# A change to a kernel

A Trainium2 kernel in raw Bass. Each change is traced through the code before it is run; then its result is given, and at the end why.

## The inputs

From the reference program:

~~~python
kernel_name = 'mk_macaron_d1_jaxref_r8_f244ec'
_drawn_inputs = setup_inputs
def setup_inputs(seed: int=0):
    np.random.seed(seed)
    _w = jnp.asarray
    def _L0_attn_setup():
        import jax, jax.numpy as jnp
        import numpy as np
        B, T, D, P, ALPHA, PR = (4, 512, 128, 64, 4, 64)
        key = jax.random.key(seed)
        ks = jax.random.split(key, 9)
        g = lambda k, shape, scale: jax.random.normal(k, shape, jnp.float32) * scale
        return {'x': jax.random.normal(ks[0], (B, T, D), jnp.float32), 'W_toP': g(ks[1], (D, P), D ** (-0.5)), 'W_U': g(ks[2], (D, P, ALPHA), D ** (-0.5)), 'W_F': g(ks[3], (D, P), D ** (-0.5)), 'W_V': g(ks[4], (P, ALPHA), 1.0), 'W_lam': g(ks[5], (P, PR), P ** (-0.5)), 'B_mat': g(ks[6], (P, PR), P ** (-0.5)), 'C_mat': g(ks[7], (PR, P), PR ** (-0.5)), 'W_fromP': g(ks[8], (P, D), P ** (-0.5))}
    _L0_attn_in = _L0_attn_setup()
    def _L0_ffn_setup():
        import jax, jax.numpy as jnp
        import numpy as np
        HIDDEN = 128
        NUM_EXPERTS = 8
        TOP_K = 2
        B, S = (2, 256)
        key = jax.random.key(seed)
        k1, k2, k3, k4, k5 = jax.random.split(key, 5)
        d, dff, E = (HIDDEN, 4 * HIDDEN, NUM_EXPERTS)
        x = jax.random.normal(k1, (B, S, d), dtype=jnp.float32)
        W1 = jax.random.normal(k2, (E, d, dff), dtype=jnp.float32) * (1.0 / np.sqrt(d))
        b1 = jax.random.normal(k3, (E, dff), dtype=jnp.float32) * 0.01
        W2 = jax.random.normal(k4, (E, dff, d), dtype=jnp.float32) * (1.0 / np.sqrt(dff))
        b2 = jax.random.normal(k5, (E, d), dtype=jnp.float32) * 0.01
        return {'x': x, 'W1': W1, 'b1': b1, 'W2': W2, 'b2': b2}
    _L0_ffn_in = _L0_ffn_setup()
    _d = {'L0_attn_x': _L0_attn_in['x'], 'L0_attn_W_toP': _L0_attn_in['W_toP'], 'L0_attn_W_U': _L0_attn_in['W_U'], 'L0_attn_W_F': _L0_attn_in['W_F'], 'L0_attn_W_V': _L0_attn_in['W_V'], 'L0_attn_W_lam': _L0_attn_in['W_lam'], 'L0_attn_B_mat': _L0_attn_in['B_mat'], 'L0_attn_C_mat': _L0_attn_in['C_mat'], 'L0_attn_W_fromP': _L0_attn_in['W_fromP'], 'L0_ffn_W1': _L0_ffn_in['W1'], 'L0_ffn_b1': _L0_ffn_in['b1'], 'L0_ffn_W2': _L0_ffn_in['W2'], 'L0_ffn_b2': _L0_ffn_in['b2']}
    _x0 = _d['L0_attn_x']
    _d['L0_attn_x'] = jax.random.normal(jax.random.fold_in(jax.random.key(seed), 1), (16, 512, 128), dtype=_x0.dtype)
    del _x0
    return _d
def setup_inputs(seed=0):
    import zlib
    import numpy as np
    out = dict(_drawn_inputs(seed))
    spreads = {}
    factors = {'L0_ffn_b1': 8.0, 'L0_ffn_b2': 8.0}
    for name, (base, spread) in spreads.items():
        noise = np.random.default_rng([zlib.crc32(name.encode()), seed]).standard_normal(out[name].shape)
        drawn = base * np.exp(spread * noise) if base else spread * noise
        out[name] = jnp.asarray(drawn.astype(out[name].dtype))
    for name, factor in factors.items():
        out[name] = (out[name] * factor).astype(out[name].dtype)
    return out
~~~

## The kernel

This version passes the check below. Parts that the changes do not touch are left out, as marked.

~~~python
from contextlib import ExitStack
import concourse.bass as bass
from concourse import mybir
F32, F16, I32 = mybir.dt.float32, mybir.dt.float16, mybir.dt.int32
ALU = mybir.AluOpType
ACT = mybir.ActivationFunctionType
AX = mybir.AxisListType
PE_E, ACT_E, DVE_E = mybir.EngineType.PE, mybir.EngineType.Activation, mybir.EngineType.DVE
P = 128
EPS = 1e-5
def macaron_kernel(nc, x, W_toP, W_U, W_F, W_V, W_lam, B_mat, C_mat, W_fromP, W1, b1, W2, b2, out):
    B, T, D = x.shape
    E, _, DFF = W1.shape
    R = W_lam.shape[1]
    NA = W_U.shape[2]
    N = B * T
    NT = N // P
    FT = 256
    SUB = FT // P
    NJ = N // FT + E - 1
# ... lines 21 to 27 stand in the diff
    GRP = 16
    WS = CH * 2 * P
    assert D == P and T == 4 * P and N // 2 >= 2048 and NJ % 2 == 1 and XC * P == 2 * T
    x_t = x.rearrange("b (t p) d -> p (b t) d", p=P)
    with ExitStack() as ctx:
        def sb(name, shape, dt=F32):
            return ctx.enter_context(nc.sbuf_tensor(name, shape, dt))
        def sem(name):
            return ctx.enter_context(nc.semaphore(name))
        rows = nc.dram_tensor("rows", [N + 1, RW], F32, kind="Internal").ap()
        x1d = nc.dram_tensor("x1d", [N, D], F32, kind="Internal").ap()
        rows_t = rows[1:N + 1, :].rearrange("(t p) d -> p t d", p=P)
        x1_t = x1d.rearrange("(t p) d -> p t d", p=P)
        ps = ctx.enter_context(nc.psum_tensor("ps", [P, 8, 512], F32))
        H = [ps[:, 2 * e:2 * e + 2, :].rearrange("p a (b n) -> p (a b) n", n=FT) for e in range(2)]
        Y = [ps[:, 4 + k, :].rearrange("p (s n) -> p s n", s=SUB) for k in range(2)]
        XTP = ps[:, 6, 0:FT]
        X = sb("X", [P, NT, RW])
        bn = sb("bn", [P, NT, 6])
        w1s = sb("w1s", [P, E, WS], F16)
        w2s = sb("w2s", [P, E, CH, 2 * P], F16)
        w1r = sb("w1r", [P, E, DFF])
        w2r = sb("w2r", [P, E, CH, D])
        b1r = sb("b1r", [E * CH, P])
        b1t = sb("b1t", [P, E * CH])
        b2r = sb("b2r", [P, E, D])
        b2t = sb("b2t", [P, E, D])
# ... lines 55 to 61 stand in the diff
        ident = sb("ident", [P, P])
        ones = sb("ones", [P, P])
        ones16 = sb("ones16", [P, P], F16)
        upper16 = sb("upper16", [P, P], F16)
        ones_row = sb("ones_row", [P, E * NT], F16)
        iota_i = sb("iota_i", [P, P], I32)
        iota_f = sb("iota_f", [P, P])
        iota_h = sb("iota_h", [P, P], F16)
        tokid_i = sb("tokid_i", [P, NT // GRP, GRP], I32)
        tokid = sb("tokid", [P, NT], F16)
        goff = sb("goff", [P, NT // GRP])
        jstart_i = sb("jstart_i", [P, NJ + 1], I32)
        jstart = sb("jstart", [P, NJ + 1])
        cls_s = sb("cls_s", [P, NT])
        r_i = sb("r_i", [P, NT], I32)
# ... lines 77 to 84 left out
        n8_i = sb("n8_i", [P, E], I32)
# ... lines 86 to 88 left out
        a_f = sb("a_f", [P, NT])
        b_h = sb("b_h", [P, NT], F16)
        a_h = sb("a_h", [P, NT], F16)
        a_i = sb("a_i", [P, NT], I32)
        b_i = sb("b_i", [P, NT], I32)
# ... lines 94 to 106 stand in the diff
        l_v = sb("l_v", [P, NT])
# ... lines 108 to 121 stand in the diff
        wt = sb("wt", [P, R])
        wtT = sb("wtT", [R, P])
        wf = sb("wf", [P, R])
        bm = sb("bm", [R, R])
        cm = sb("cm", [R, R])
# ... lines 127 to 135 left out
        XN = [pool2[:, k * XC * D:(k + 1) * XC * D].rearrange("p (t d) -> p t d", d=D) for k in range(2)]
        XT = [pool2[:, (2 + k) * XC * D:(3 + k) * XC * D].rearrange("p (h t) -> p h t", h=2) for k in range(2)]
        FG = pool1[:, 0:T]
        UU, LAM, SS = ([pool1[:, (1 + 2 * i + k) * T:(2 + 2 * i + k) * T] for k in range(2)] for i in range(3))
# ... lines 140 to 143 left out
        zero_row = sem("zero_row")
# ... lines 145 to 155 left out
        stats_ready = sem("stats_ready")
        oh_ready = sem("oh_ready")
        rank_ready = sem("rank_ready")
        sel_ready = sem("sel_ready")
        perm_ready = sem("perm_ready")
# ... lines 161 to 181 stand in the diff
        mev = sem("mev")
        mu = sem("mu")
        mfg = sem("mfg")
        muu = sem("muu")
        mlam = sem("mlam")
        msig = sem("msig")
        mscan = sem("mscan")
# ... lines 189 to 214 stand in the diff
        def _(sp):
            for c in range(2):
                sp.dma_start(X[:, c * XC:(c + 1) * XC, 0:D], x_t[:, c * XC:(c + 1) * XC, :]).then_inc(x_in[c], 16)
            sp.dma_start(w1r[:], W1.rearrange("e d f -> d e f")).then_inc(w_in[0], 16)
            for c in range(2, 5):
                sp.dma_start(X[:, c * XC:(c + 1) * XC, 0:D], x_t[:, c * XC:(c + 1) * XC, :]).then_inc(x_in[c], 16)
            sp.dma_start(w2r[:], W2.rearrange("e (c p) d -> p e c d", p=P)).then_inc(w_in[2], 16)
            for c in range(5, NX):
                sp.dma_start(X[:, c * XC:(c + 1) * XC, 0:D], x_t[:, c * XC:(c + 1) * XC, :]).then_inc(x_in[c], 16)
            sp.dma_start(b1r[:], b1.rearrange("e (c p) -> (e c) p", p=P)).then_inc(w_in[1], 16)
            sp.dma_start(b2r[:], b2.rearrange("e d -> (e d)")[None, :].to_broadcast([P, E * D]).rearrange("p (e d) -> p e d", e=E)).then_inc(w_in[3], 16)
            sp.dma_start(wtop[:], W_toP).then_inc(a_in, 16)
            sp.dma_start(wu[:], W_U).then_inc(a_in, 16)
            sp.dma_start(wv[:], W_V.rearrange("p a -> (p a)")[None, :].to_broadcast([P, R * NA]).rearrange("p (r a) -> p r a", a=NA)).then_inc(a_in, 16)
            sp.dma_start(wf[:], W_F).then_inc(a_in, 16)
            sp.dma_start(bm[:], B_mat).then_inc(a_in, 16)
            sp.dma_start(cm[:], C_mat).then_inc(a_in, 16)
            sp.dma_start(wfp[:], W_fromP).then_inc(a_in, 16)
# ... lines 233 to 246 stand in the diff
                sp.wait_ge(stats_ready, 2 + g + 1)
# ... lines 248 to 255 stand in the diff
            nc.gpsimd.iota(tokid_i[:], [[0, NT // GRP], [P, GRP]], base=1, channel_multiplier=1)
            nc.gpsimd.iota(jstart_i[:], [[FT, NJ + 1]], base=0, channel_multiplier=0).then_inc(const_pool, 1)
            pool.wait_ge(const_dve, 2)
            nc.gpsimd.affine_select(out=ident[:], in_=ident[:], compare_op=ALU.is_equal, fill=0.0, base=0,
                                    pattern=[[-1, P]], channel_multiplier=1)
            nc.gpsimd.affine_select(out=upper16[:], in_=upper16[:], compare_op=ALU.is_gt, fill=0.0, base=0,
                                    pattern=[[1, P]], channel_multiplier=-1).then_inc(const_pool, 1)
            for r in range(2):
                dst = x1d if r == 0 else out.rearrange("b t d -> (b t) d")
# ... lines 265 to 307 stand in the diff
            act.wait_ge(w_in[2], 16)
# ... lines 309 to 348 stand in the diff
                if q >= 2:
                    act.wait_ge(mxt, q - 1)
                for u in range(XC):
                    t = q * XC + u
                    ins = nc.scalar.activation(XN[q % 2][:, u, :], X[:, t, 0:D], ACT.Identity,
                                               bias=nmr[:, t:t + 1], scale=X[:, t, D + 1:D + 2])
                ins.then_inc(mxn, 1)
# ... lines 356 to 381 left out
        def _(pe):
# ... lines 383 to 385 left out
            nc.tensor.transpose(ps[:, 7, 0:E * CH], b1r[:], ident[0:E * CH, 0:E * CH]).then_inc(misc_pe, 1)
# ... lines 387 to 394 left out
            nc.tensor.matmul(ps[:, 6, 0:3], ones[:], sq[:, 0:3], start=True, stop=True).then_inc(misc_pe, 1)
            def sort(r):
# ... lines 397 to 400 left out
                for t in range(NT):
                    if t % GRP == 0:
                        pe.wait_ge(sel_ready, r * (NT // GRP) + t // GRP + 1)
                    g = t // GRP
                    ins = nc.tensor.matmul(ps[:, 7, g * NB:(g + 1) * NB], onehot_b[:, t, :], onehot_a[:, t, :],
# ... lines 406 to 430 stand in the diff
                            nc.tensor.matmul(Y[tile.k][:, s, :], hhi[tile.k][e][:, c, tok], w,
                                             start=first, stop=False, skip_group_check=True)
                            ins = nc.tensor.matmul(Y[tile.k][:, s, 0:P], hlo[tile.k][e][:, c, tok], wh, start=False,
# ... lines 434 to 449 stand in the diff
                            pe.wait_ge(xlo_ready, tile.done())
                        for s in range(SUB):
# ... lines 452 to 464 stand in the diff
            def xpose(q):
                pe.wait_ge(mxn, q + 1)
                if q >= 1:
                    pe.wait_ge(mev, q)
                for u in range(XC):
                    ins = nc.tensor.transpose(ps[:, u // 4, (u % 4) * P:(u % 4 + 1) * P], XN[q % 2][:, u, :], ident[:])
                ins.then_inc(mxt, 1)
            def outp(q):
# ... lines 473 to 475 left out
                for h in range(2):
                    for u in range(4):
                        o = ps[:, 5 + h, u * P:(u + 1) * P]
                        nc.tensor.matmul(o, XT[q % 2][:, h, u * P:(u + 1) * P], m1[:], start=True, stop=False)
                        ins = nc.tensor.matmul(o, SS[q % 2][:, u * P:(u + 1) * P], m2[h][:], start=False, stop=True)
                ins.then_inc(mout, 1)
# ... lines 482 to 501 left out
        @block.vector
        def _(dve):
            v = nc.vector
            count = [0]
            def link(ins):
# ... lines 507 to 513 stand in the diff
            v.memset(ones[:], 1.0)
            v.memset(ones16[:], 1.0)
# ... lines 516 to 523 stand in the diff
            v.memset(goff[:, 0:1], 0.0).then_inc(const_dve, 1)
            dve.wait_ge(const_pool, 1)
            v.tensor_copy(iota_f[:], iota_i[:])
            v.tensor_copy(iota_h[:], iota_i[:])
            v.tensor_copy(jstart[:], jstart_i[:])
            link(v.tensor_copy(tokid[:], tokid_i[:].rearrange("p g t -> p (g t)")))
            def moments(t0, n):
# ... lines 531 to 533 left out
                v.tensor_tensor(a, me, mo, ALU.add)
                v.tensor_tensor(b, me, mo, ALU.subtract)
                link(v.tensor_tensor(c, qe, qo, ALU.add))
                v.tensor_scalar(X[:, s, D], a, 0.5, None, ALU.mult)
                link(v.scalar_tensor_tensor(out=w, in0=b, scalar=0.25, in1=b, op0=ALU.mult, op1=ALU.mult))
                link(v.scalar_tensor_tensor(out=b, in0=c, scalar=1.0 / D, in1=w, op0=ALU.mult, op1=ALU.add))
                link(v.tensor_scalar(w, b, EPS, None, ALU.add))
                link(v.tensor_scalar(yi, w.bitcast(I32), 1, None, ALU.arith_shift_right))
                link(v.tensor_scalar(yi, yi, -1.0, float(0x5F3759DF), ALU.mult, ALU.add))
                g = yi.bitcast(F32)
                for _ in range(4):
                    link(v.tensor_tensor(a, g, g, ALU.mult))
                    link(v.scalar_tensor_tensor(out=c, in0=a, scalar=-0.5, in1=w, op0=ALU.mult, op1=ALU.mult))
                    link(v.scalar_tensor_tensor(out=y, in0=c, scalar=1.5, in1=g, op0=ALU.add, op1=ALU.mult))
                    g = y
                v.tensor_copy(X[:, s, D + 1], y)
            def class_sum(t0, n):
                s = slice(t0, t0 + n)
                link(v.tensor_tensor(l_a[:, s], X[:, s, 0], X[:, s, 1], ALU.add))
                link(v.scalar_tensor_tensor(out=l_b[:, s], in0=X[:, s, D], scalar=-2.0, in1=l_a[:, s],
                                            op0=ALU.mult, op1=ALU.add))
                return v.tensor_tensor(cls_s[:, s], l_b[:, s], l_y[:, s], ALU.mult)
            for g in range(2):
                for c in range(g * NX // 2, (g + 1) * NX // 2):
                    dve.wait_ge(x_in[c], 16)
                    for t in range(c * XC, (c + 1) * XC):
                        ins = v.bn_stats(bn[:, t, :], X[:, t, 0:D])
                link(ins)
# ... lines 562 to 564 left out
            def sort(r):
# ... lines 566 to 569 left out
                v.scalar_tensor_tensor(out=l_a[:], in0=cls_s[:], scalar=0.0, in1=r_a[:], op0=ALU.is_ge, op1=ALU.mult)
                link(v.scalar_tensor_tensor(out=l_b[:], in0=cls_s[:], scalar=0.0, in1=r_b[:], op0=ALU.is_lt,
                                            op1=ALU.mult))
                link(v.tensor_tensor(r_a[:], r_f[:], l_a[:], ALU.subtract))
                link(v.tensor_tensor(r_i[:], r_a[:], l_b[:], ALU.add))
# ... lines 575 to 580 left out
                link(v.tensor_tensor_scan(cum[:], ones_row[:], ps[:, 1, :], 0.0, ALU.mult, ALU.add))
                cum3 = cum[:].rearrange("p (e t) -> p e t", e=E)
                posf = posv[:].rearrange("p e t -> p (e t)")
                v.tensor_tensor(posf, cum[:], ps[:, 0, :], ALU.add)
                link(v.tensor_copy(t8[:, 1:E + 1], cum3[:, :, NT - 1]))
                link(v.tensor_tensor(n8[:], t8[:, 1:E + 1], t8[:, 0:E], ALU.subtract))
                link(v.tensor_scalar(n8_i[:], n8[:], float(FT - 1), None, ALU.add))
                link(v.tensor_scalar(n8_i[:], n8_i[:], 8, 8, ALU.arith_shift_right, ALU.arith_shift_left))
                link(v.tensor_copy(n8[:], n8_i[:]))
                link(v.tensor_tensor_scan(pc[:, 1:E + 1], ones_row[:, 0:E], n8[:], 0.0, ALU.mult, ALU.add))
                link(v.tensor_tensor(sh8[:], pc[:, 0:E], t8[:, 0:E], ALU.subtract))
                link(v.tensor_tensor(posf, posf, ps[:, 1, :], ALU.subtract))
                link(v.tensor_tensor(posv[:], posv[:], sh8[:].rearrange("p (e a) -> p e a", a=1).to_broadcast([P, E, NT]),
                                     ALU.add))
                link(v.tensor_tensor(posv[:], posv[:], oh[:], ALU.mult))
                link(v.tensor_reduce(pos[:], posv[:].rearrange("p e t -> p t e"), AX.X, ALU.add))
# ... lines 597 to 601 left out
                for g in range(NT // GRP):
# ... lines 603 to 606 left out
                                         iota_h[:, None, 0:NB].to_broadcast([P, GRP, NB]), ALU.is_equal))
                    v.tensor_tensor(onehot_b[:, s, :], wide(b_h, P),
                                    iota_h[:, None, :].to_broadcast([P, GRP, P]), ALU.is_equal)
                    v.tensor_tensor(onehot_a[:, s, :], onehot_a[:, s, :], wide(tokid, NB),
# ... lines 611 to 625 stand in the diff
                link(v.tensor_tensor(gm[:], gm[:], goff[:].rearrange("p (g a) -> p g a", a=1).to_broadcast([P, NT // GRP, NB]),
                                     ALU.mult))
                link(v.tensor_tensor(gm[:], gm[:], gp, ALU.add))
# ... lines 629 to 635 stand in the diff
            link(v.tensor_tensor(wu[:], wu[:], wv[:], ALU.mult))
            link(v.tensor_reduce(wt[:], wu[:], AX.X, ALU.add))
            v.tensor_tensor(wt[:], wt[:], wtop[:], ALU.add).then_inc(att_dve, 1)
            dve.wait_ge(misc_pe, 2)
# ... lines 640 to 653 left out
            v.tensor_copy(scl[:, 0:3], ps[:, 6, 0:3])
            link(v.tensor_copy(b1t[:], ps[:, 7, 0:E * CH]))
            link(v.tensor_scalar(scl[:, 2:3], scl[:, 2:3], 4.0, None, ALU.mult))
            link(v.scalar_tensor_tensor(out=scl[:, 0:1], in0=scl[:, 0:1], scalar=4.0 * D, in1=scl[:, 2:3],
                                        op0=ALU.mult, op1=ALU.add))
            link(v.tensor_scalar(sbit[:, 0:2], scl[:, 0:2].bitcast(I32), 23, None, ALU.arith_shift_right))
            link(v.tensor_scalar(sbit[:, 0:2], sbit[:, 0:2], 60.0, None, ALU.max))
            link(v.tensor_scalar(sbit[:, 0:2], sbit[:, 0:2], -1.0, 156.0 + 254.0, ALU.mult, ALU.add))
            link(v.tensor_scalar(sbit[:, 0:2], sbit[:, 0:2], 1, None, ALU.arith_shift_right))
            link(v.tensor_tensor(sbit[:, 2:3], sbit[:, 0:1], sbit[:, 1:2], ALU.add))
            link(v.tensor_scalar(sbit[:, 2:3], sbit[:, 2:3], -1.0, 3.0 * 127.0 - 2.0, ALU.mult, ALU.add))
            link(v.tensor_scalar(scl_i[:, 0:3], sbit[:, 0:3], 23, None, ALU.arith_shift_left))
            link(v.tensor_copy(scl[:, 0:3], scl_i[:, 0:3].bitcast(F32)))
            v.tensor_scalar(b1t[:], b1t[:], scl[:, 0:1], None, ALU.mult).then_inc(scale_ready, 1)
            dve.wait_ge(w_in[3], 16)
            v.tensor_tensor(b2t[:, 0:E - 1, :], b2r[:, 0:E - 1, :], b2r[:, 1:E, :], ALU.add)
            link(v.tensor_tensor(b2t[:, E - 1, :], b2r[:, E - 1, :], b2r[:, 0, :], ALU.add))
            link(v.tensor_scalar(b2t[:], b2t[:], 0.25, None, ALU.mult))
            dve.wait_ge(w_hi, 1)
            v.scalar_tensor_tensor(out=w1s[:, :, DFF:2 * DFF], in0=w1r[:], scalar=scl[:, 0:1], in1=w1s[:, :, 0:DFF],
                                   op0=ALU.mult, op1=ALU.subtract).then_inc(w_split, 1)
            sort(0)
            dve.wait_ge(w_hi, 2)
# ... lines 677 to 725 stand in the diff
                    dve.wait_ge(x1_in[c], 16)
                    for t in range(c * XC, (c + 1) * XC):
                        ins = v.bn_stats(bn[:, t, :], X[:, t, 0:D])
                link(ins)
                moments(2 * g * XC, 2 * XC)
                s = slice(2 * g * XC, 2 * (g + 1) * XC)
                v.scalar_tensor_tensor(out=nmr[:, s], in0=X[:, s, D], scalar=-1.0, in1=l_y[:, s], op0=ALU.mult,
                                       op1=ALU.mult).then_inc(ln2_ready, 1)
            def add_out(q):
                dve.wait_ge(mout, q + 1)
                for h in range(2):
                    s = slice(q * XC + 4 * h, q * XC + 4 * h + 4)
                    ins = v.tensor_tensor(X[:, s, 0:D], X[:, s, 0:D],
                                          ps[:, 5 + h, :].rearrange("p (t d) -> p t d", d=D), ALU.add)
                ins.then_inc(mx2, 1)
                dve.wait_ge(mx2, q + 1)
                for t in range(q * XC, (q + 1) * XC):
                    ins = v.bn_stats(bn[:, t, :], X[:, t, 0:D])
                link(ins)
# ... lines 745 to 749 left out
            for q in range(NPAIR):
# ... lines 751 to 756 left out
                v.tensor_tensor_scan(SS[q % 2][:], LAM[q % 2][:], UU[q % 2][:], 0.0, ALU.mult,
                                     ALU.add).then_inc(mscan, 1)
# ... lines 759 to 765 left out
def kernel(**inputs):
    import numpy as _np
    import concourse.bacc as _bacc
    from concourse import mybir as _mybir
    from concourse.bass_utils import run_bass_kernel_spmd as _run
# ... lines 771 to 781 left out
~~~

## The check

Each version is built for the chip and then run in the instruction-level simulator with its race detector on. The run must end, and the outputs must be finite and agree with the reference within bounds. A version can fail by a data race, a semaphore race, a deadlock, NaN or inf, wrong values, a read of memory that it has not written, or a refusal by the build. The simulator fills memory that was never written with NaN and refuses most reads of bytes that still belong to an earlier tile. The race detector takes semaphore waits and drains, with what follows from them, as order. Queue order serves between TensorE's matmuls and transposes, except in the row-tile case below; on another engine it does not order a compute instruction's write after an earlier compute instruction's read, whatever the distance. It also counts as data races, when nothing orders them, two engines on one PSUM bank and 32-partition quadrant, reads included; two matmuls from different row tiles of one tiling mode into one bank and quadrant; and two Pool instructions in which different Q7 cores both read or both write the same 16 partitions, the cores being counted from each operand's start partition. A wait on an engine's compute instruction covers its earlier compute instructions. Most reads of SBUF or PSUM bytes last written under another tensor's name are refused, padding included.

## Change 1, to the kernel above

~~~diff
--- before.py
+++ after.py
@@ -21,7 +21,9 @@
     NB = NJ * SUB
     CH = DFF // P
     RW = D + 2
-    LOOPED = (NJ - 4) // 2 * 2
+    SLOTS = 4
+    LOOPED = (NJ - SLOTS - 3) // SLOTS * SLOTS
+    AHEAD, BEHIND = 3, 2
     XC = 8
     NX = NT // XC
     NPAIR = B // 2
@@ -55,7 +57,8 @@
         onehot_b = sb("onehot_b", [P, NT, P], F16)
         onehot_a = sb("onehot_a", [P, NT, NB], F16)
         sq = sb("sq", [P, 4])
-        junk = sb("junk", [P, 1024])
+        zeros = sb("zeros", [P, RW])
+        sq_junk = sb("sq_junk", [P, E * CH])
         scl = sb("scl", [P, 4])
         scl_i = sb("scl_i", [P, 4], I32)
         sbit = sb("sbit", [P, 4], I32)
@@ -94,13 +97,15 @@
         gm = sb("gm", [P, NT // GRP, NB])
         g_f = sb("g_f", [P, NB])
         s_f = sb("s_f", [P, NB])
-        places = sb("places", [P, NJ + 3, 2 * SUB], I32)
-        staged = [sb(f"staged{k}", [P, 2 * SUB], I32) for k in range(2)]
+        places = sb("places", [P, NJ + AHEAD + BEHIND, 2 * SUB], I32)
+        staged = sb("staged", [P, SLOTS, 2 * SUB], I32)
         tcmp = sb("tcmp", [P, NJ + 1, E])
-        tcls = sb("tcls", [P, NJ + 2])
-        tcl1 = sb("tcl1", [P, NJ + 2])
-        tabf = sb("tabf", [P, NJ + 1, 8])
-        tab = sb("tab", [P, NJ + 1, 8], I32)
+        tcls = sb("tcls", [P, NJ + 1])
+        tcl1 = sb("tcl1", [P, NJ + 1])
+        tabf = sb("tabf", [P, 5, NJ + 1])
+        tab_w = sb("tab_w", [P, NJ + 1, 2], I32)
+        tab_b1 = sb("tab_b1", [P, NJ + 1, 2], I32)
+        tab_b2 = sb("tab_b2", [P, NJ + 1], I32)
         l_a = sb("l_a", [P, NT])
         l_b = sb("l_b", [P, NT])
         l_c = sb("l_c", [P, NT])
@@ -108,14 +113,14 @@
         l_i = sb("l_i", [P, NT], I32)
         l_y = sb("l_y", [P, NT])
         nmr = sb("nmr", [P, NT])
-        G = [sb(f"G{k}", [P, SUB, RW]) for k in range(2)]
+        G = [sb(f"G{k}", [P, SUB, RW]) for k in range(SLOTS)]
         xn = sb("xn", [P, SUB, D])
         xhi = [sb(f"xhi{k}", [P, FT], F16) for k in range(2)]
         xlo = [sb(f"xlo{k}", [P, FT], F16) for k in range(2)]
         h32 = [sb(f"h32_{e}", [P, CH, FT]) for e in range(2)]
         hhi = [[sb(f"hhi{k}{e}", [P, CH, FT], F16) for e in range(2)] for k in range(2)]
         hlo = [[sb(f"hlo{k}{e}", [P, CH, FT], F16) for e in range(2)] for k in range(2)]
-        O = [sb(f"O{k}", [P, SUB, D]) for k in range(2)]
+        O = [sb(f"O{k}", [P, SUB, D]) for k in range(SLOTS)]
         wtop = sb("wtop", [P, R])
         wu = sb("wu", [P, R, NA])
         wv = sb("wv", [P, R, NA])
@@ -161,21 +166,21 @@
         route_ready = sem("route_ready")
         idx_staged = sem("idx_staged")
         pool_past = sem("pool_past")
-        gath = [sem("gath0"), sem("gath1")]
+        gath = [sem(f"gath{k}") for k in range(SLOTS)]
         xn_ready = sem("xn_ready")
         xt_ready = sem("xt_ready")
         xhi_ready = sem("xhi_ready")
         xlo_ready = sem("xlo_ready")
-        h_ready = sem("h_ready")
-        relu_done = sem("relu_done")
+        h_ready = [sem(f"h_ready{e}") for e in range(2)]
+        relu_done = [sem(f"relu_done{e}") for e in range(2)]
         hi_dve = sem("hi_dve")
         hi_act = sem("hi_act")
-        lo_done = sem("lo_done")
+        lo_done = [sem(f"lo_done{e}") for e in range(2)]
         res_done = sem("res_done")
         y_ready = sem("y_ready")
         y_half = sem("y_half")
         o_ready = sem("o_ready")
-        scat = [sem("scat0"), sem("scat1")]
+        scat = [sem(f"scat{k}") for k in range(SLOTS)]
         ln2_ready = sem("ln2_ready")
         mxn = sem("mxn")
         mxt = sem("mxt")
@@ -189,26 +194,52 @@
         mout = sem("mout")
         mx2 = sem("mx2")
         block = ctx.enter_context(nc.Block())
+        def of_slot(k):
+            return (NJ - k + SLOTS - 1) // SLOTS
         class Tile:
-            def __init__(self, r, t, off):
-                self.r, self.t, self.off, self.k = r, t, off, off % 2
+            def __init__(self, r, t, off, known):
+                self.r, self.t, self.off, self.known = r, t, off, known
+                self.k, self.slot = off % 2, off % SLOTS
             def __add__(self, n):
-                return Tile(self.r, self.t, self.off + n)
+                return Tile(self.r, self.t, self.off + n, self.known)
             def j(self):
-                return self.t * 2 + self.off
-            def done(self, m=1, short=0):
-                return self.t * (2 * m) + (self.r * NJ + self.off + 1) * m - short
-            def slot(self, m):
-                before = self.r * ((NJ + 1) // 2 if self.k == 0 else NJ // 2)
-                return self.t * m + (before + self.off // 2 + 1) * m
-        def steps(eng, r, step):
-            for j in (-1, 0, 1):
-                step(Tile(r, 0, j))
-            with eng.Fori(0, LOOPED // 2) as t:
-                step(Tile(r, t, 2), loop=True)
-                step(Tile(r, t, 3), loop=True)
-            for j in range(2 + LOOPED, NJ + 1):
-                step(Tile(r, 0, j))
+                return self.t * SLOTS + self.off
+            def done(self):
+                count = self.r * NJ + self.off + 1
+                return self.known[count] if self.known else count
+            def moved(self):
+                count = self.r * of_slot(self.slot) + self.off // SLOTS + 1
+                return self.known[-count] if self.known else 16 * SUB * count
+        def steps(eng, r, step, load, last):
+            for j in range(-1, SLOTS):
+                load(j, 0, 1)
+                step(Tile(r, 0, j, None))
+            with eng.Fori(0, LOOPED // SLOTS) as t:
+                known = {}
+                for off in range(0, 2 * SLOTS + 2):
+                    known[r * NJ + off + 1] = eng.snap(t * SLOTS + (r * NJ + off + 1))
+                first = r * (NJ // SLOTS)
+                for c in range(first + 1, first + 5):
+                    known[-c] = eng.snap(t * (16 * SUB) + 16 * SUB * c)
+                load(SLOTS, t, SLOTS)
+                for off in range(SLOTS, 2 * SLOTS):
+                    step(Tile(r, t, off, known), loop=True)
+            for j in range(SLOTS + LOOPED, last + 1):
+                load(j, 0, 1)
+                step(Tile(r, 0, j, None))
+        def table(engine, tab, width, top, back=0):
+            held = {}
+            def load(off, t, n):
+                tiles = [m for m in range(off - back, off + n) if 0 <= m < NJ]
+                if not tiles:
+                    return
+                _, vals = nc.values_load_multi_w_load_instructions(
+                    tab[0:1, bass.ds(t * (SLOTS * width) + tiles[0] * width, len(tiles) * width)], engines=[engine],
+                    min_val=0, max_val=top,
+                    skip_runtime_bounds_check_because="the table is worked out from classes clamped to 0 .. E - 1")
+                for i, m in enumerate(tiles):
+                    held[m] = vals[i * width:(i + 1) * width]
+            return held, load
         def has(tile, loop, ahead):
             return loop or 0 <= tile.off + ahead < NJ
         @block.sync
@@ -233,14 +264,14 @@
             sp.wait_ge(const_dve, 1)
             sp.dma_start(wL[0:R, R:2 * R], W_lam).then_inc(a_in, 16)
             sp.dma_start(wL[R:2 * R, 0:R], W_lam).then_inc(a_in, 16)
-            sp.dma_start(rows[0:1, :], junk[0:1, 0:RW]).then_inc(zero_row, 16)
+            sp.dma_start(rows[0:1, :], zeros[0:1, 0:RW]).then_inc(zero_row, 16)
             for g in range(2):
                 sp.wait_ge(stats_ready, g + 1)
                 s = slice(g * NT // 2, (g + 1) * NT // 2)
                 sp.dma_start(rows_t[:, s, :], X[:, s, :]).then_inc(rows_out[0], 16)
             sp.wait_ge(rows_out[0], 32)
-            sp.wait_ge(scat[0], 16 * SUB * ((NJ + 1) // 2))
-            sp.wait_ge(scat[1], 16 * SUB * (NJ // 2))
+            for k in range(SLOTS):
+                sp.wait_ge(scat[k], 16 * SUB * of_slot(k))
             for c in range(NX):
                 sp.dma_start(X[:, c * XC:(c + 1) * XC, 0:D], x1_t[:, c * XC:(c + 1) * XC, :]).then_inc(x1_in[c], 16)
             for g in range(NPAIR // 2):
@@ -248,8 +279,8 @@
                 s = slice(2 * g * XC, 2 * (g + 1) * XC)
                 sp.dma_start(rows_t[:, s, :], X[:, s, :]).then_inc(rows_out[1], 16)
             sp.wait_ge(rows_out[1], 16 * NPAIR // 2)
-            sp.wait_ge(scat[0], 2 * 16 * SUB * ((NJ + 1) // 2))
-            sp.wait_ge(scat[1], 2 * 16 * SUB * (NJ // 2))
+            for k in range(SLOTS):
+                sp.wait_ge(scat[k], 2 * 16 * SUB * of_slot(k))
         @block.gpsimd
         def _(pool):
             nc.gpsimd.iota(iota_i[:], [[1, P]], base=0, channel_multiplier=0)
@@ -265,43 +296,42 @@
                 def gather(tile, idx):
                     for s in range(SUB):
                         nc.gpsimd.indirect_dma_start(
-                            out=G[tile.k][:, s, :], out_offset=None, in_=rows,
-                            in_offset=bass.IndirectOffsetOnAxis(ap=idx[:, s:s + 1], axis=0)).then_inc(gath[tile.k], 16)
+                            out=G[tile.slot][:, s, :], out_offset=None, in_=rows,
+                            in_offset=bass.IndirectOffsetOnAxis(ap=idx[:, s:s + 1], axis=0)).then_inc(gath[tile.slot], 16)
                 def scatter(tile, idx):
                     for s in range(SUB):
                         nc.gpsimd.indirect_dma_start(
                             out=dst, out_offset=bass.IndirectOffsetOnAxis(ap=idx[:, SUB + s:SUB + s + 1], axis=0),
-                            in_=O[tile.k][:, s, :], in_offset=None,
-                            bounds_check=N - 1, oob_is_err=False).then_inc(scat[tile.k], 16)
+                            in_=O[tile.slot][:, s, :], in_offset=None,
+                            bounds_check=N - 1, oob_is_err=False).then_inc(scat[tile.slot], 16)
+                def stage(off, t, n):
+                    if n > 1:
+                        nc.gpsimd.tensor_copy(staged[:], places[:, bass.ds(t * SLOTS + off + AHEAD, SLOTS), :]).then_inc(
+                            idx_staged, 1)
+                        pool.wait_ge(idx_staged, t + (1 + r * LOOPED // SLOTS))
                 def step(tile, loop=False):
-                    if loop:
-                        idx = staged[tile.k][:]
-                        nc.gpsimd.tensor_copy(
-                            idx, places[:, bass.ds(tile.j() + 2, 1), :].rearrange("p a b -> p (a b)")).then_inc(idx_staged, 1)
-                        pool.wait_ge(idx_staged, tile.t * 2 + (tile.off - 1 + r * LOOPED))
-                    elif tile.off == -1:
+                    if tile.off == -1:
                         pool.wait_ge(route_ready, 1 + r)
                         pool.wait_ge(rows_out[r], 32 if r == 0 else 16 * (NPAIR // 2))
                         pool.wait_ge(zero_row, 16)
-                        gather(tile + 1, places[:, 0, :])
-                        gather(tile + 2, places[:, 1, :])
+                        for m in range(AHEAD):
+                            gather(tile + 1 + m, places[:, m, :])
                         return
-                    else:
-                        idx = places[:, tile.off + 2, :]
-                    if has(tile, loop, 2):
-                        pool.wait_ge(res_done, tile.done())
+                    idx = staged[:, tile.slot, :] if loop else places[:, tile.off + AHEAD, :]
+                    if has(tile, loop, AHEAD):
+                        if tile.off >= 1:
+                            pool.wait_ge(res_done, (tile + -1).done())
+                            pool.sem_inc(pool_past, 1)
+                        gather(tile + AHEAD, idx)
+                    if tile.off >= BEHIND:
+                        pool.wait_ge(o_ready, (tile + -BEHIND).done())
                         pool.sem_inc(pool_past, 1)
-                        gather(tile + 2, idx)
-                    if tile.off >= 1:
-                        prev = tile + -1
-                        pool.wait_ge(o_ready, prev.done())
-                        pool.sem_inc(pool_past, 1)
-                        scatter(prev, idx)
-                steps(pool, r, step)
+                        scatter(tile + -BEHIND, idx)
+                steps(pool, r, step, stage, NJ - 1 + BEHIND)
         @block.scalar
         def _(act):
             act.wait_ge(const_dve, 1)
-            nc.scalar.activation(sq[:, 3:4], junk[:, 0:1], ACT.Relu)
+            nc.scalar.activation(sq[:, 3:4], zeros[:, 0:1], ACT.Relu)
             act.wait_ge(w_in[0], 16)
             nc.scalar.activation(onehot_b[:, 0:32, :].rearrange("p a b -> p (a b)"), w1r[:].rearrange("p e f -> p (e f)"),
                                  ACT.Square, accum_out=sq[:, 0:1])
@@ -309,40 +339,38 @@
             nc.scalar.activation(onehot_b[:, 32:64, :].rearrange("p a b -> p (a b)"), w2r[:].rearrange("p e c f -> p (e c f)"),
                                  ACT.Square, accum_out=sq[:, 1:2])
             act.wait_ge(misc_pe, 1)
-            nc.scalar.activation(junk[:, 512:512 + E * CH], ps[:, 7, 0:E * CH], ACT.Square,
+            nc.scalar.activation(sq_junk[:], ps[:, 7, 0:E * CH], ACT.Square,
                                  accum_out=sq[:, 2:3]).then_inc(sq_done, 1)
             act.wait_ge(scale_ready, 1)
             nc.scalar.activation(w1s[:, :, 0:DFF], w1r[:], ACT.Identity, scale=scl[:, 0:1]).then_inc(w_hi, 1)
             nc.scalar.activation(w2s[:, :, :, 0:P], w2r[:], ACT.Identity, scale=scl[:, 1:2]).then_inc(w_hi, 1)
             def ffn(r):
-                def relu(tile, e, offs):
-                    act.wait_ge(h_ready, tile.done(2, 1 - e))
+                held, load = table(ACT_E, tab_b1[:].rearrange("p j e -> p (j e)"), 2, (E - 1) * CH)
+                def relu(tile, e):
+                    act.wait_ge(h_ready[e], tile.done())
                     if tile.off >= 1:
-                        act.wait_ge(lo_done, (tile + -1).done(2, 1 - e))
+                        act.wait_ge(lo_done[e], (tile + -1).done())
                     for c in range(CH):
                         ins = nc.scalar.activation(h32[e][:, c, :], H[e][:, c, :], ACT.Relu,
-                                                   bias=b1t[:, bass.ds(offs[e] + c, 1)])
-                    ins.then_inc(relu_done, 1)
+                                                   bias=b1t[:, bass.ds(held[tile.off][e] + c, 1)])
+                    ins.then_inc(relu_done[e], 1)
                 def step(tile, loop=False):
                     if has(tile, loop, 0):
-                        _, offs = nc.values_load_multi_w_load_instructions(
-                            tab[0:1, bass.ds(tile.j(), 1), 4:6].rearrange("p a b -> p (a b)"), engines=[ACT_E],
-                            min_val=0, max_val=(E - 1) * CH)
-                        relu(tile, 0, offs)
+                        relu(tile, 0)
                     if has(tile, loop, 1):
                         nxt = tile + 1
                         act.wait_ge(xt_ready, nxt.done())
                         if tile.off >= 1:
-                            act.wait_ge(h_ready, (tile + -1).done(2))
+                            act.wait_ge(h_ready[1], (tile + -1).done())
                         nc.scalar.activation(xhi[nxt.k][:], XTP, ACT.Copy).then_inc(xhi_ready, 1)
                     if has(tile, loop, 0):
-                        relu(tile, 1, offs)
-                        act.wait_ge(relu_done, tile.done(2))
+                        relu(tile, 1)
+                        act.wait_ge(relu_done[1], tile.done())
                         if tile.off >= 2:
                             act.wait_ge(y_ready, (tile + -2).done())
                         nc.scalar.activation(hhi[tile.k][1][:], h32[1][:], ACT.Copy).then_inc(hi_act, 1)
                 act.wait_ge(route_ready, 1 + r)
-                steps(act, r, step)
+                steps(act, r, step, load, NJ - 1)
             ffn(0)
             def norm(q):
                 act.wait_ge(ln2_ready, q // 2 + 1)
@@ -406,25 +434,28 @@
                                            start=(t == 0), stop=(t == NT - 1), skip_group_check=True)
                 ins.then_inc(perm_ready, 1)
             def ffn(r):
-                def layer1(tile, e, offs):
+                held, load = table(PE_E, tab_w[:].rearrange("p j e -> p (j e)"), 2, (E - 1) * WS, back=1)
+                w1v = w1s[:].rearrange("p e f -> p (e f)")
+                w2v = w2s[:].rearrange("p e c f -> p (e c f)")
+                def layer1(tile, e):
                     pe.wait_ge(xlo_ready, tile.done())
                     if tile.off >= 1:
-                        pe.wait_ge(relu_done, (tile + -1).done(2, 1 - e))
+                        pe.wait_ge(relu_done[e], (tile + -1).done())
                     for c in range(CH):
-                        hi = w1v[:, bass.ds(offs[e] + c * P, P)]
-                        lo = w1v[:, bass.ds(offs[e] + DFF + c * P, P)]
+                        hi = w1v[:, bass.ds(held[tile.off][e] + c * P, P)]
+                        lo = w1v[:, bass.ds(held[tile.off][e] + DFF + c * P, P)]
                         o = H[e][:, c, :]
                         nc.tensor.matmul(o, hi, xhi[tile.k][:], start=True, stop=False)
                         nc.tensor.matmul(o, hi, xlo[tile.k][:], start=False, stop=False)
                         ins = nc.tensor.matmul(o, lo, xhi[tile.k][:], start=False, stop=True)
-                    ins.then_inc(h_ready, 1)
-                def layer2(tile, e, offs):
-                    pe.wait_ge(lo_done, tile.done(2, 1 - e))
+                    ins.then_inc(h_ready[e], 1)
+                def layer2(tile, e):
+                    pe.wait_ge(lo_done[e], tile.done())
                     if e == 0 and tile.off >= 2:
                         pe.wait_ge(o_ready, (tile + -2).done())
                     for c in range(CH):
-                        w = w2v[:, bass.ds(offs[e] + c * 2 * P, 2 * P)]
-                        wh = w2v[:, bass.ds(offs[e] + c * 2 * P, P)]
+                        w = w2v[:, bass.ds(held[tile.off][e] + c * 2 * P, 2 * P)]
+                        wh = w2v[:, bass.ds(held[tile.off][e] + c * 2 * P, P)]
                         for s in range(SUB):
                             tok = slice(s * P, (s + 1) * P)
                             first = e == 0 and c == 0 and s == 0
@@ -434,16 +465,10 @@
                                                    stop=(e == 1 and c == CH - 1), skip_group_check=True)
                     if e == 1:
                         ins.then_inc(y_ready, 1)
-                w1v = w1s[:].rearrange("p e f -> p (e f)")
-                w2v = w2s[:].rearrange("p e c f -> p (e c f)")
                 def step(tile, loop=False):
                     now, nxt, was = has(tile, loop, 0), has(tile, loop, 1), tile.off >= 1
-                    if now or was:
-                        _, offs = nc.values_load_multi_w_load_instructions(
-                            tab[0:1, bass.ds(tile.j(), 1), 0:4].rearrange("p a b -> p (a b)"), engines=[PE_E],
-                            min_val=0, max_val=(E - 1) * WS)
                     if now:
-                        layer1(tile, 0, offs[2:4])
+                        layer1(tile, 0)
                     if nxt:
                         pe.wait_ge(xn_ready, (tile + 1).done())
                         if tile.off >= 0:
@@ -452,13 +477,13 @@
                             ins = nc.tensor.transpose(XTP[:, s * P:(s + 1) * P], xn[:, s, :], ident[:])
                         ins.then_inc(xt_ready, 1)
                     if was:
-                        layer2(tile + -1, 0, offs[0:2])
+                        layer2(tile + -1, 0)
                     if now:
-                        layer1(tile, 1, offs[2:4])
+                        layer1(tile, 1)
                     if was:
-                        layer2(tile + -1, 1, offs[0:2])
+                        layer2(tile + -1, 1)
                 pe.wait_ge(route_ready, 1 + r)
-                steps(pe, r, step)
+                steps(pe, r, step, load, NJ)
             sort(0)
             pe.wait_ge(w_split, 2)
             ffn(0)
@@ -507,7 +532,7 @@
                 count[0] += 1
                 ins.then_inc(dve_step, 1)
                 dve.wait_ge(dve_step, count[0])
-            v.memset(junk[:], 0.0)
+            v.memset(zeros[:], 0.0)
             v.memset(wL[:], 0.0).then_inc(const_dve, 1)
             v.memset(ident[:], 1.0)
             v.memset(upper16[:], 1.0).then_inc(const_dve, 1)
@@ -516,8 +541,6 @@
             v.memset(ones_row[:], 1.0)
             v.memset(t8[:, 0:1], 0.0)
             v.memset(pc[:, 0:1], 0.0)
-            v.memset(tcls[:], 0.0)
-            v.memset(tabf[:], 0.0)
             v.memset(places[:], 0)
             for g in range(1, NT // GRP):
                 v.memset(goff[:, g:g + 1], float(g * GRP * P))
@@ -611,15 +634,16 @@
                                     ALU.mult).then_inc(sel_ready, 1)
                 link(v.tensor_tensor(tcmp[:], jstart[:].rearrange("p (j a) -> p j a", a=1).to_broadcast([P, NJ + 1, E]),
                                      pc[:, None, 1:E + 1].to_broadcast([P, NJ + 1, E]), ALU.is_ge))
-                link(v.tensor_reduce(tcls[:, 1:NJ + 2], tcmp[:], AX.X, ALU.add))
+                link(v.tensor_reduce(tcls[:], tcmp[:], AX.X, ALU.add))
                 link(v.tensor_scalar(tcls[:], tcls[:], float(E - 1), None, ALU.min))
                 link(v.tensor_scalar(tcl1[:], tcls[:], float(E - 1), -float(E), ALU.is_ge, ALU.mult))
                 link(v.scalar_tensor_tensor(out=tcl1[:], in0=tcls[:], scalar=1.0, in1=tcl1[:], op0=ALU.add, op1=ALU.add))
-                for col, src, at, by in ((0, tcls, 0, WS), (1, tcl1, 0, WS), (2, tcls, 1, WS), (3, tcl1, 1, WS),
-                                         (4, tcls, 1, CH), (5, tcl1, 1, CH), (6, tcls, 1, D)):
-                    ins = v.tensor_scalar(tabf[:, :, col], src[:, at:at + NJ + 1], float(by), None, ALU.mult)
+                for col, (src, by) in enumerate(((tcls, WS), (tcl1, WS), (tcls, CH), (tcl1, CH), (tcls, D))):
+                    ins = v.tensor_scalar(tabf[:, col, :], src[:], float(by), None, ALU.mult)
                 link(ins)
-                v.tensor_copy(tab[:], tabf[:])
+                v.tensor_copy(tab_w[:], tabf[:, 0:2, :].rearrange("p c j -> p j c"))
+                v.tensor_copy(tab_b1[:], tabf[:, 2:4, :].rearrange("p c j -> p j c"))
+                v.tensor_copy(tab_b2[:], tabf[:, 4, :])
                 dve.wait_ge(perm_ready, r + 1)
                 gp = ps[:, 7, 0:NT // GRP * NB].rearrange("p (g n) -> p g n", n=NB)
                 link(v.tensor_scalar(gm[:], gp, 0.0, None, ALU.is_gt))
@@ -629,7 +653,7 @@
                 link(v.tensor_reduce(g_f[:], gm[:].rearrange("p g n -> p n g"), AX.X, ALU.add))
                 v.tensor_copy(places[:, 0:NJ, 0:SUB], g_f[:].rearrange("p (j s) -> p j s", s=SUB))
                 link(v.tensor_scalar(s_f[:], g_f[:], 0.0, float(2 * N + 1), ALU.is_equal, ALU.mult))
-                v.scalar_tensor_tensor(out=places[:, 3:NJ + 3, SUB:2 * SUB], in0=g_f[:].rearrange("p (j s) -> p j s", s=SUB),
+                v.scalar_tensor_tensor(out=places[:, AHEAD + BEHIND:, SUB:2 * SUB], in0=g_f[:].rearrange("p (j s) -> p j s", s=SUB),
                                        scalar=-1.0, in1=s_f[:].rearrange("p (j s) -> p j s", s=SUB), op0=ALU.add,
                                        op1=ALU.add).then_inc(route_ready, 1)
             dve.wait_ge(a_in, 16 * 9)
@@ -677,49 +701,55 @@
             v.scalar_tensor_tensor(out=w2s[:, :, :, P:2 * P], in0=w2r[:], scalar=scl[:, 1:2], in1=w2s[:, :, :, 0:P],
                                    op0=ALU.mult, op1=ALU.subtract).then_inc(w_split, 1)
             def ffn(r):
+                held, load = table(DVE_E, tab_b2[:], 1, (E - 1) * D)
+                b2v = b2t[:].rearrange("p e d -> p (e d)")
+                def normalise(tile):
+                    dve.wait_ge(gath[tile.slot], tile.moved())
+                    if tile.off >= 1:
+                        dve.wait_ge(xt_ready, (tile + -1).done())
+                    for s in range(SUB):
+                        g = G[tile.slot]
+                        ins = v.tensor_scalar(xn[:, s, :], g[:, s, 0:D], g[:, s, D:D + 1], g[:, s, D + 1:D + 2],
+                                              ALU.subtract, ALU.mult)
+                    ins.then_inc(xn_ready, 1)
                 def step(tile, loop=False):
+                    if tile.off == -1:
+                        normalise(tile + 1)
                     nxt = tile + 1
-                    if has(tile, loop, 1):
-                        dve.wait_ge(gath[nxt.k], nxt.slot(16 * SUB))
-                        if tile.off >= 0:
-                            dve.wait_ge(xt_ready, tile.done())
-                        for s in range(SUB):
-                            ins = v.tensor_scalar(xn[:, s, :], G[nxt.k][:, s, 0:D], G[nxt.k][:, s, D:D + 1],
-                                                  G[nxt.k][:, s, D + 1:D + 2], ALU.subtract, ALU.mult)
-                        ins.then_inc(xn_ready, 1)
                     if has(tile, loop, 0):
-                        _, offs = nc.values_load_multi_w_load_instructions(
-                            tab[0:1, bass.ds(tile.j(), 1), 6:7].rearrange("p a b -> p (a b)"), engines=[DVE_E],
-                            min_val=0, max_val=(E - 1) * D)
-                        dve.wait_ge(relu_done, tile.done(2, 1))
+                        dve.wait_ge(relu_done[0], tile.done())
                         if tile.off >= 2:
                             dve.wait_ge(y_ready, (tile + -2).done())
                         v.tensor_copy(hhi[tile.k][0][:], h32[0][:]).then_inc(hi_dve, 1)
-                        if tile.off >= 2:
-                            dve.wait_ge(scat[tile.k], (tile + -2).slot(16 * SUB))
-                        bias = b2t[:].rearrange("p e d -> p (e d)")[:, bass.ds(offs[0], D)]
-                        for s in range(SUB):
-                            ins = v.tensor_tensor(O[tile.k][:, s, :], G[tile.k][:, s, 0:D], bias, ALU.add)
-                        ins.then_inc(res_done, 1)
-                        dve.wait_ge(hi_dve, tile.done())
-                        v.tensor_tensor(hlo[tile.k][0][:], h32[0][:], hhi[tile.k][0][:],
-                                        ALU.subtract).then_inc(lo_done, 1)
                     if has(tile, loop, 1):
                         dve.wait_ge(xhi_ready, nxt.done())
                         v.tensor_tensor(xlo[nxt.k][:], XTP, xhi[nxt.k][:], ALU.subtract).then_inc(xlo_ready, 1)
                     if has(tile, loop, 0):
+                        dve.wait_ge(hi_dve, tile.done())
+                        v.tensor_tensor(hlo[tile.k][0][:], h32[0][:], hhi[tile.k][0][:],
+                                        ALU.subtract).then_inc(lo_done[0], 1)
+                        if tile.off >= SLOTS:
+                            dve.wait_ge(scat[tile.slot], (tile + -SLOTS).moved())
+                        for s in range(SUB):
+                            ins = v.tensor_tensor(O[tile.slot][:, s, :], G[tile.slot][:, s, 0:D],
+                                                  b2v[:, bass.ds(held[tile.off][0], D)], ALU.add)
+                        ins.then_inc(res_done, 1)
+                    if has(tile, loop, 2):
+                        normalise(tile + 2)
+                    if tile.off >= 1:
+                        prev = tile + -1
+                        o = O[prev.slot][:]
+                        dve.wait_ge(y_ready, prev.done())
+                        v.scalar_tensor_tensor(out=o, in0=Y[prev.k][:, :, 0:P], scalar=scl[:, 2:3], in1=o, op0=ALU.mult,
+                                               op1=ALU.add).then_inc(y_half, 1)
+                        dve.wait_ge(y_half, prev.done())
+                        v.scalar_tensor_tensor(out=o, in0=Y[prev.k][:, :, P:2 * P], scalar=scl[:, 2:3], in1=o,
+                                               op0=ALU.mult, op1=ALU.add).then_inc(o_ready, 1)
+                    if has(tile, loop, 0):
                         dve.wait_ge(hi_act, tile.done())
                         v.tensor_tensor(hlo[tile.k][1][:], h32[1][:], hhi[tile.k][1][:],
-                                        ALU.subtract).then_inc(lo_done, 1)
-                    if tile.off >= 1:
-                        prev = tile + -1
-                        dve.wait_ge(y_ready, prev.done())
-                        v.scalar_tensor_tensor(out=O[prev.k][:], in0=Y[prev.k][:, :, 0:P], scalar=scl[:, 2:3],
-                                               in1=O[prev.k][:], op0=ALU.mult, op1=ALU.add).then_inc(y_half, 1)
-                        dve.wait_ge(y_half, prev.done())
-                        v.scalar_tensor_tensor(out=O[prev.k][:], in0=Y[prev.k][:, :, P:2 * P], scalar=scl[:, 2:3],
-                                               in1=O[prev.k][:], op0=ALU.mult, op1=ALU.add).then_inc(o_ready, 1)
-                steps(dve, r, step)
+                                        ALU.subtract).then_inc(lo_done[1], 1)
+                steps(dve, r, step, load, NJ)
             ffn(0)
             def ln2(g):
                 for c in (2 * g, 2 * g + 1):
~~~

### Trace

1. The hunks, in order.
- Constants: SLOTS=4, AHEAD=3, BEHIND=2. With N=8192, NJ=39, so LOOPED=(39-7)//4*4=32.
- `junk` becomes `zeros` and `sq_junk`.
- `places` becomes [P,44,4] and `staged` becomes one [P,4,4] tensor. `tcls`, `tcl1` and `tabf` are reshaped. `tab` splits into `tab_w`, `tab_b1` and `tab_b2`.
- `G` and `O` get four slots.
- `gath` and `scat` become four semaphores each; `h_ready`, `relu_done` and `lo_done` become two each.
- `Tile`, `steps`, `table`: snapped wait values and batched register loads.
- SP: the scatter waits go over four slots.
- Pool: gathers three ahead, scatters two behind, one index copy per loop trip.
- ACT, PE, DVE: new waits; the DVE step is reordered.
- DVE: memsets removed and tables rebuilt.

2. Do the loops cover every tile? The head runs -1..3. The loop runs t=0..7 with offs 4..7, so tiles 4..35. The tail runs 36..38 on ACT, 36..39 on PE and DVE, 36..40 on Pool. The last loop gather is 35+3=38, below 39. PE reaches layer2 of 38 at 39, and Pool scatters 38 at 40. All covered.

3. Do the snapped values match? `done` needs keys for offs 1..8, and `range(0, 2 * SLOTS + 2)` gives 0..9, each growing 4 per trip. For `moved`, `of_slot` gives 10, 10, 10, 9. In r=0 the counts are 1..3 and the keys 1..4. In r=1 the counts are 11..13 for slots 0-2 and 10..12 for slot 3; `first`=9 gives keys 10..13. Each trip adds 32, which is one tile per slot. The final totals agree with SP's `16 * SUB * of_slot(k)`.

4. Tables. `tcls[:]` is reduced over all 40 columns and `tabf` is written in all five rows, so the removed memsets leave no hole. The unlinked copies into `tab_*` are followed by linked DVE instructions and by `route_ready`, which cover them before any load. In the loop PE loads tiles 3..7 (back=1), so `layer2(tile + -1)` at off 4 has `held[3]`. At 36 it reloads 35 and 36; at 39 it loads 38 only. Indexing is by tile m, without the former shift of one. Values agree.

5. Index rows. Tile off uses row off+3: its gather half is tile off+3, and its scatter half sits at `AHEAD + BEHIND + j`, giving j=off-2. Row 43 at off 40 is the last of 44. The staged copy starts at row 4t+7, and slot k=off%4 then picks row 4t+off+3. Right.

6. `G` reuse. Gather of j+3 writes slot (j-1)%4 and waits `res_done` of j-1, after both readers on DVE. Off 0 fills the unused slot 3. `O` reuse: the residual waits `scat` of tile-4. Reading `O` back in the next step is a same-engine read after write, and the `hi_dve` wait of that step covers it; `y_half` orders the second add. Closed.

7. PSUM and the halves. `H[e]`: layer1 waits `relu_done[e]` of the previous tile. `Y[k]`: layer2 waits `o_ready` of tile-2. XTP in bank 6: ACT waits `xt_ready`, DVE waits `xhi_ready`, and layer1's `xlo_ready` wait precedes PE's next transpose. `xhi` reuse waits `h_ready[1]` of tile-1, and `xlo` inherits that through `xhi_ready`. `h32[e]` waits `lo_done[e]`; `hhi` and `hlo` wait `y_ready` of tile-2. `xn` waits `xt_ready`. No two engines meet in a bank.

8. Can the new order deadlock? At DVE step j, `normalise(j+2)` needs the gather issued at Pool step j-1, which needs `res_done` of j-2; the earlier Pool step needed `o_ready` of j-4. `scat` of j-4 is issued at Pool step j-2. `y_ready` of j-1 needs `lo_done[1]` of j-1, which ended step j-1. `hi_act` of j needs layer1(j,1), which needs only `relu_done[1]` of j-1. At the start, tile -1 normalises 0, converts 0, then normalises 1 after `xt_ready` of 0. No cycle.

9. `staged` reuse: is the copy at the top of a trip ordered after the previous trip's index reads? The writer is `nc.gpsimd.tensor_copy(staged[:], places[...])`, over all four slots. The readers are the gathers and scatters through `idx = staged[:, tile.slot, :]`. Take t=0 ending at j=7: Pool waits `res_done` of 6, gathers 10 from `staged[:,3,0:2]`, waits `o_ready` of 5, scatters 5 from `staged[:,3,2:4]`. Trip t=1 then starts with the copy. The only wait in `stage`, on `idx_staged`, comes after the write.

10. What had the two removed buffers relied on? Slot k was rewritten at step j+2. Before that, step j+1 waited `res_done` of j+1, and DVE had by then waited `gath` of j+2 and `scat` of j-1, both readers of that slot. That order was complete. Now, `o_ready` of 5 comes in DVE step 6 after `normalise(8)`, so gathers up to 8 are known landed. Gathers 9 and 10 and scatter 5 have nobody's wait before the copy. `pool_past` is a Pool increment with no printed wait on it, and it precedes these DMAs.

11. Does Pool's queue close it? The Trainium skill's GPSIMD page says consecutive Pool instructions are not a barrier between the Q7 cores, and its DMA page has a pair of Q7 cores generate the descriptors. Six other cores could then overwrite their partitions of `staged` while indices are still read. The check does not count queue order for a compute instruction's write after an earlier compute instruction's read on Pool, whatever the distance. Whether the index read is charged to the Pool instruction or to the DMA, no wait covers it.

12. Remaining places. `zeros` is written before `const_dve` 1, and SP and ACT wait for that. `sq_junk` is only written. Space: -3448 for junk, +64, -8, -960 for tables, +4128 for slots, so about 224 bytes per partition less. Seven more semaphores are small against the 256 on the core, of which some are reserved. The number of registers that the snaps need cannot be judged from the print.

13. Weighing. Values, counts, banks and waits hold everywhere else. The unordered overwrite of `staged` at the second loop trip recurs on every schedule, so a data race is the forecast. The doubt is whether the detector tracks the offset operand of an indirect DMA as a read.

Verdict before the run: it fails with a data race (chance of passing: 30 in 100).

### Result

The version failed with a data race.

~~~text
RaceCondition: Single-core race (core 0)
WRITE(staged) without proper synchronization with prior op READ(staged) that updates scat3 to 16, but this WRITE only waited on scat3 >= 0.
Prior Instruction I-233 :  PL DMACopy out=[dt.float32@x1d_set:[[128, 8192], [1, 128]]] in=[dt.float32@O3_set:[[256, 128], [1, 128]], dt.int32@staged_set+6:[[16, 128], [1, 1]], R[Pool_val_8191_231]] queue=qPoolDynamic mode=Copy oob_is_err=False cce_op=AluOpType.bypass single_packet=False ant_dge_precooked=False  update:S[scat3]+=16
Current Instruction I-185 :  PL TensorCopy out=[dt.int32@staged_set:[[16, 128], [1, 16]]] in=[dt.int32@places_set:R[Pool_tmp_194][[176, 128], [1, 16]]]  update:S[idx_staged]++1
~~~

## Trying a fix

Step 10 found it. The pair in the message is `scatter` of tile 3, reading `staged_set+6` at step 5, against the next `stage` copy. Besides scatter 5, scatters 3 and 4 are unwaited there. Copying only slot off % 4 at step off leaves DVE's existing `gath` and `scat` waits in between.

~~~diff
--- before.py
+++ after.py
@@ -305,9 +305,9 @@
                             in_=O[tile.slot][:, s, :], in_offset=None,
                             bounds_check=N - 1, oob_is_err=False).then_inc(scat[tile.slot], 16)
-                def stage(off, t, n):
-                    if n > 1:
-                        nc.gpsimd.tensor_copy(staged[:], places[:, bass.ds(t * SLOTS + off + AHEAD, SLOTS), :]).then_inc(
-                            idx_staged, 1)
-                        pool.wait_ge(idx_staged, t + (1 + r * LOOPED // SLOTS))
+                def stage(tile):
+                    nc.gpsimd.tensor_copy(
+                        staged[:, tile.slot, :],
+                        places[:, bass.ds(tile.j() + AHEAD, 1), :].rearrange("p a b -> p (a b)")).then_inc(idx_staged, 1)
+                    pool.wait_ge(idx_staged, tile.t * SLOTS + (tile.off - SLOTS + 1 + r * LOOPED))
                 def step(tile, loop=False):
                     if tile.off == -1:
@@ -318,4 +318,6 @@
                             gather(tile + 1 + m, places[:, m, :])
                         return
+                    if loop:
+                        stage(tile)
                     idx = staged[:, tile.slot, :] if loop else places[:, tile.off + AHEAD, :]
                     if has(tile, loop, AHEAD):
@@ -328,5 +330,5 @@
                         pool.sem_inc(pool_past, 1)
                         scatter(tile + -BEHIND, idx)
-                steps(pool, r, step, stage, NJ - 1 + BEHIND)
+                steps(pool, r, step, lambda off, t, n: None, NJ - 1 + BEHIND)
         @block.scalar
         def _(act):
~~~

Before slot k is rewritten at step j+4, Pool has waited `res_done` of j+2, issued after DVE's waits for gather j+3 and scatter j-2, the slot's only readers. The copy count is 4t + off - 3 plus 32 in the second round, so it starts at 1 and 33. No tensor grows. The main risks are register pressure from four dynamic copies and waits per trip, and a race elsewhere that this one hid. Chance of passing: 80 in 100.

The patched version passed the check.

The run confirms that per-slot copies remove the race, and that nothing else failed behind it; a chip was not tried. The patch cures the fault: each index copy now follows waits already present, and no wait on a data transfer is added. It gives up the single copy per loop trip, making four copies and four `idx_staged` waits instead. The register risk in the forecast did not stop this build.

## Why change 1 failed

The deciding rule is the check's: on Pool, queue order does not order a compute instruction's write after an earlier indirect DMA's index read. The index read lasts until its DMA's semaphore, so a wait or an explicit drain before the copy must imply that semaphore.

Before the change each index slot was rewritten alone, behind a `res_done` wait that implied both of its readers.

A chip is probably harmed too (not run): scatter 5 directly precedes the copy, and the Trainium skill's GPSIMD page says consecutive Pool instructions are no barrier between Q7 cores.

The trace in hindsight. The forecast was right; steps 9 to 11 decided it.

Step 10's list, "Gathers 9 and 10 and scatter 5", is short by scatters 3 and 4. Step 3's "10..12 for slot 3" is false: in pass 1 the counts used are 10 (`scat`, off 3) and 11 (`gath`, off 7); the keys 10..13 still cover them. Step 6's `hi_dve` wait is absent in DVE step 39, where tile 38's `O` is read back; the `y_half` wait of step 38 covers that read. Step 8's "needs only" is too strong: `layer1` also waits `xlo_ready` of j, which DVE raised in step j-1, so the conclusion stands.

The doubt in step 13 is settled: the index operand counts as a read held until the scatter's semaphore. The register doubt of step 12 stopped neither the failing version nor the patched version from building.

To carry over. Before a copy overwrites indices that indirect DMAs read, as when per-slot copies are batched into one over all slots, list every earlier indirect DMA that reads any byte which the copy writes, and require a wait or an explicit drain before the copy that implies each one's completion semaphore.
